# A change to a kernel

A Trainium2 kernel in raw Bass. Each change is traced through the code before it is run; then its result is given, and at the end why.

## The inputs

The reference program's inputs, by name, type and shape:

~~~text
x: float32 [8, 256, 256]
ctx_512: float32 [8, 120, 128]
L0_xattn_Wq: float32 [256, 256]
L0_xattn_bq: float32 [256]
L0_xattn_Wk: float32 [128, 256]
L0_xattn_bk: float32 [256]
L0_xattn_Wv: float32 [128, 256]
L0_xattn_bv: float32 [256]
L0_xattn_Wo: float32 [256, 256]
L0_xattn_bo: float32 [256]
L0_ffn_w_gate: float32 [1024, 256]
L0_ffn_w_up: float32 [1024, 256]
L0_ffn_w_down: float32 [256, 1024]
L1_xattn_ln1_g: float32 [256]
L1_xattn_ln1_b: float32 [256]
L1_xattn_ln2_g: float32 [256]
L1_xattn_ln2_b: float32 [256]
L1_xattn_a1_wq: float32 [16, 256, 32]
L1_xattn_a1_wk: float32 [16, 256, 32]
L1_xattn_a1_wv: float32 [16, 256, 32]
L1_xattn_a1_li1_w: float32 [512, 256]
L1_xattn_a1_li1_b: float32 [256]
L1_xattn_a1_lnx_g: float32 [256]
L1_xattn_a1_lnx_b: float32 [256]
L1_xattn_a1_lny_g: float32 [256]
L1_xattn_a1_lny_b: float32 [256]
L1_xattn_a1_ln3_g: float32 [256]
L1_xattn_a1_ln3_b: float32 [256]
L1_xattn_a1_li2_w: float32 [256, 1024]
L1_xattn_a1_li2_b: float32 [1024]
L1_xattn_a1_li3_w: float32 [1024, 256]
L1_xattn_a1_li3_b: float32 [256]
L1_xattn_a2_wq: float32 [16, 256, 32]
L1_xattn_a2_wk: float32 [16, 128, 32]
L1_xattn_a2_wv: float32 [16, 128, 32]
L1_xattn_a2_li1_w: float32 [512, 256]
L1_xattn_a2_li1_b: float32 [256]
L1_xattn_a2_lnx_g: float32 [256]
L1_xattn_a2_lnx_b: float32 [256]
L1_xattn_a2_lny_g: float32 [128]
L1_xattn_a2_lny_b: float32 [128]
L1_xattn_a2_ln3_g: float32 [256]
L1_xattn_a2_ln3_b: float32 [256]
L1_xattn_a2_li2_w: float32 [256, 1024]
L1_xattn_a2_li2_b: float32 [1024]
L1_xattn_a2_li3_w: float32 [1024, 256]
L1_xattn_a2_li3_b: float32 [256]
L1_ffn_W1: float32 [8, 256, 1024]
L1_ffn_W2: float32 [8, 1024, 256]
L1_ffn_Wg: float32 [256, 8]
L1_ffn_bg: float32 [8]
~~~

## The kernel

This version passes the check below. Parts that the changes do not touch are left out, as marked.

~~~python
from contextlib import ExitStack
import concourse.bass as bass
from concourse import mybir
F32 = mybir.dt.float32
BF16 = mybir.dt.bfloat16
F32R = mybir.dt.float32r
I32 = mybir.dt.int32
ALU = mybir.AluOpType
ACT = mybir.ActivationFunctionType
AX = mybir.AxisListType
P = 128
B, S, D = 8, 256, 256
# ... lines 13 to 15 left out
HD = HEADS * D1
INNER = 1024
E = 8
T = S // P
KC = D // P
HC = INNER // P
TILES = B * T
TOKENS = B * S
NP = B // 2
PT_TILES = 2 * T
PS = 2 * S
# ... lines 27 to 29 left out
EARLY_TILES = TILES - TILES // (B // 2)
# ... lines 31 to 35 left out
L0_UNITS, A1_UNITS, A2_UNITS = 2 * B, 4 * B, 2 * B
TOTAL_AT, ROUND_AT = 4, (6, 9, 12)
FIRST = {"L0": 0, "a1": L0_UNITS, "a2": L0_UNITS + A1_UNITS}
COUNT = {"L0": L0_UNITS, "a1": A1_UNITS, "a2": A2_UNITS}
def build(nc, ins, out):
    ctx = ExitStack()
    with ctx:
# ... lines 43 to 58 left out
        onehot = sb("onehot", [P, TILES + 1, E], BF16)
# ... lines 60 to 69 left out
        max_rows = layer("max_rows", [P, T, P])
# ... lines 71 to 84 left out
        BC = ["L0_xattn_bv", "L0_xattn_bo", "L1_xattn_ln1_g", "L1_xattn_ln1_b", "L1_xattn_ln2_g", "L1_xattn_ln2_b",
              "L1_xattn_a1_li1_b", "L1_xattn_a1_li3_b", "L1_xattn_a2_li1_b", "L1_xattn_a2_li3_b"]
        bvec = layer("bvec", [P, len(BC), D])
        x_all = sb("x_all", [P, TILES, D], F32, ctx, "right")
        y_all = sb("y_all", [P, TILES, D], F32, arena_mem, "right")
# ... lines 90 to 111 left out
        def bv(n, tiles=PT_TILES):
            return bvec[:, BC.index(n):BC.index(n) + 1, :].to_broadcast([P, tiles, D])
# ... lines 114 to 134 left out
        PT_SECOND = {"L0": view(r_a, 6400, [4, 2 * S]), "a1": view(r_w, 3072, [4, 2 * S]), "a2": view(r_k, 0, [4, 2 * S])}
# ... lines 136 to 152 left out
        QT = [view(r_q, 2048 * p, [4, PS]) for p in range(NP)]
        KT = [view(r_k, 2048 * p, [4, PS]) for p in range(NP)]
        V1 = [view(r_v, 2048 * p, [PT_TILES, HD]) for p in range(NP)]
# ... lines 156 to 170 left out
        LI = {"a1": dict(li1=view(r_w, 0, [4, D]), li2=view(r_w, 1024, [KC, INNER]), li3=view(r_w, 3072, [HC, D])),
              "a2": dict(li1=view(r_w, 0, [4, D]), li2=view(r_w, 1024, [KC, INNER]), li3=view(r_w, 3072, [HC, D]))}
        CTX_STATS, CTX_APPLY = (16, 17, 18, 19), (23, 24, 25, 26)
        MOVED_AT = 12
        LN_W = 80
        NMX, RS, AM, SC, SU, SGT, SUT, SD = 320, 336, 352, 356, 360, 364, 372, 380
        LG, EQ, LMX, IDX = 384, 416, 448, 452
        AM2, SC2, SU2 = 456, 458, 460
        def sa(at, n, rows=P):
            return small[0:rows, at:at + n]
        def li1_banks(p, a):
# ... lines 182 to 187 stand in the diff
            return ps[:, 4 * h + b, :] if n == 1 else ps[:, 4 * h + b:4 * h + b + n, :]
        def row_bank(j, n=1):
            return ps[:, j, :] if n == 1 else ps[:, j:j + n, :]
        def key_bank(j, n=1):
            return ps[:, 4 + j, :] if n == 1 else ps[:, 4 + j:4 + j + n, :]
        def max_bank():
            return key_bank(2)
        def out_width(n):
            return 2 * S if UNIT_OF[n][0] == "a2" else S
        def both_bank(x):
            return row_bank(2)[:, S * x:S * (x + 1)]
# ... lines 199 to 201 left out
        def sums_bank(n, x):
            at = S * x if UNIT_OF[n][0] == "a2" else 0
            return row_bank(3)[:, at:at + S]
# ... lines 205 to 218 left out
        tile_row = area.take(TILES * LATER).rearrange("p (t b) -> p t b", t=TILES)
# ... lines 220 to 237 left out
        ps = ctx.enter_context(nc.psum_tensor("ps", [P, 8, 512], F32))
        area_w = Area(r_w, 0, 5120)
        ROUTES = [Route(0, EARLY, EARLY_TILES, area, Area(flat_max, 0, T * P), Area(r_a, 9472, 10432)),
                  Route(EARLY, LATER, TILES, area_w, area_w, area_w)]
        def first_weights(b):
            return (b + 2) % W1_BUFS
        NAMES = ["x_loaded0", "x_loaded1", "x_loaded2", "x_loaded3", "x0_half", "xh0_half", "ctx_loaded", "w0_loaded", "pv_loaded", "bv0_loaded", "bv_loaded",
                 "q_loaded0", "q_loaded1", "q_loaded2", "wo_loaded", "moe_loaded", "a1_loaded", "li_a1_loaded", "a2_loaded",
                 "ctx2_loaded", "li_a2_loaded", "x5_stored", "x5h_stored",
                 "const_ready", "masks_ready", "sel_ready", "pvT_done", "pv_ready", "bkm_ready", "vm_zeroed",
# ... lines 248 to 254 stand in the diff
                 "li1_done", "xb_ready", "yb_ready", "xh3_ready", "x3T_done", "ft3_ready", "xhq_ready", "xqT_done", "ftq_ready",
                 "r_done", "r_ready", "dn_done", "y_ready", "cxh_ready", "cyT_done", "cyT_ready", "d_lid_ready",
                 "x5_last_stored", "x5h_last_stored", "x5_half", "chosen", "x5_ready", "dn_half", "xh_half", "xT_half", "fq_half", "logits_done", "lg_ready", "x_pre_ready"]
        w2_loaded = ctx.enter_context(nc.semaphore("w2_loaded"))
        sem = {n: layer_sems.enter_context(nc.semaphore(n)) for n in NAMES}
        ENAMES = ["ids_ready", "counts_done", "route_chain", "slots_ready", "lanes_ready", "ids_done", "experts_known",
                  "xhatT_done", "feat_ready", "h_done", "gelu_done", "out_done", "z_ready"]
        es = {n: ctx.enter_context(nc.semaphore("e_" + n)) for n in ENAMES}
        w1_loaded = [ctx.enter_context(nc.semaphore(f"w1_loaded{k}")) for k in range(W1_BUFS)]
        rows_loaded = [ctx.enter_context(nc.semaphore(f"rows_loaded{k}")) for k in range(ROWS)]
        scattered = [ctx.enter_context(nc.semaphore(f"scattered{k}")) for k in range(2)]
        UNIT_OF, TOTAL = {}, L0_UNITS + A1_UNITS + A2_UNITS
        for a in ("L0", "a1", "a2"):
            per = COUNT[a] // B
            for i in range(COUNT[a]):
                UNIT_OF[FIRST[a] + i] = (a, i // per, i % per)
        def queries(n, j, x, t=None):
            a, b, m = UNIT_OF[n]
            q = (QT0 if a == "L0" else QT)[b // 2][32 * j:32 * j + 32]
# ... lines 274 to 278 left out
        def keys(n, j, x=None):
            a, b, m = UNIT_OF[n]
            if a == "L0":
                k = KM0[32 * j:32 * j + 32]
                return k[:, 2 * m:2 * m + 2, b, :] if x is None else k[:, 2 * m + x, b, :]
            if a == "a1":
                k = KT[b // 2][32 * j:32 * j + 32]
# ... lines 286 to 288 left out
        def values(n, j, x):
            a, b, m = UNIT_OF[n]
            if a == "L0":
                return VM[0:KV, b, 4 * m + j, x, :]
            if a == "a1":
                return V1[b // 2][:, (b % 2) * T + 1 - x, (4 * m + j) * D1:(4 * m + j + 1) * D1]
            return V2[b][0:KV, (4 * (2 * m + x) + j) * D1:(4 * (2 * m + x) + j + 1) * D1]
        def attended_rows(n):
            a, b, m = UNIT_OF[n]
            q = slice((b % 2) * S, (b % 2 + 1) * S)
            if a == "a2":
                return QT[b // 2][:, 2 * m:2 * m + 2, q], OS[n % 2][:, 0, :].rearrange("p (x q) -> p x q", x=2), \
                    RT[n % 2].rearrange("p (x q) -> p x q", x=2)
            return (QT0 if a == "L0" else QT)[b // 2][:, m, q], OS[n % 2][:, 0, 0:S], RT[n % 2][:, 0:S]
        def weights_buf(n):
# ... lines 304 to 306 left out
            return PT_LATER if a == "a1" and n - FIRST["a1"] > MOVED_AT else PT_SECOND[a]
# ... lines 308 to 311 left out
        with nc.Block() as block:
            @block.sync
            def _(sp):
# ... lines 315 to 355 left out
                sp.wait_ge(sem["pv_done"], FIRST["a1"] + MOVED_AT)
# ... lines 357 to 362 left out
                sp.wait_ge(sem["pv_done"], TOTAL)
# ... lines 364 to 375 left out
                for p in range(NP - 1):
# ... lines 377 to 380 left out
                    if p == 1:
                        sp.wait_ge(sem["xb_ready"], 2 * NP)
                        sp.wait_ge(sem["x_pre_ready"], TILES)
# ... lines 384 to 399 left out
            def _(pool):
# ... lines 401 to 457 left out
                def scaled(n, count):
                    pool.wait_ge(sem["rt_ready"], count)
                    pool.wait_ge(sem["os_ready"], n - L0_UNITS + 1)
                    dst, o, r = attended_rows(n)
                    pool.tensor_tensor(dst, o, r, ALU.mult).then_inc(sem["oT_ready"], 1)
                def past_maxima(a, i):
                    if i < COUNT[a]:
                        pool.wait_ge(sem["max_ready"], FIRST[a] + i + 1)
                def divided(n):
                    pool.wait_ge(sem["rec_ready"], n + 1)
                    if n >= 2:
                        pool.wait_ge(sem["oT_ready"], n - 1)
                    heads = TL[n % 2].rearrange("p (x c) -> p x c", x=2)[:, :, 0:S].rearrange("p x (k c) -> p k x c", c=32)[:, :, :, 0:16]
                    rec = head_reciprocals(n).rearrange("p (k x o) -> p k x o", x=2, o=1).to_broadcast([P, S // 32, 2, 16])
                    pool.tensor_tensor(TN[n % 2].rearrange("p (k x d) -> p k x d", x=2, d=16), heads, rec, ALU.mult
                                       ).then_inc(sem["tn_ready"], 1)
                for i in range(L0_UNITS):
# ... lines 475 to 482 stand in the diff
                rstd()
                rstd()
                rstd(twice=True)
                rstd()
                rstd()
                rstd(twice=True)
                rstd()
                rstd(twice=True)
                rstd()
                rstd(twice=True)
                rstd()
                def causal(n, h):
                    pool.wait_ge(sem["exp_done"], 2 * n + (1 if h == 1 else 2))
                    for x in range(2):
# ... lines 497 to 500 left out
                        ins_.then_inc(sem["pm_ready"], 1)
                def add_li1(t, a):
                    pool.tensor_tensor(y_all[:, t, :], y_all[:, t, :], bvec[:, BC.index(f"L1_xattn_{a}_li1_b"), :], ALU.add
                                       ).then_inc(sem["y_li1_ready"], 1)
                n0 = FIRST["a1"]
                for i in range(A1_UNITS):
                    if i >= 1:
                        pool.wait_ge(sem["pv_done"], n0 + i)
                    causal(n0 + i, 1)
                    causal(n0 + i, 0)
# ... lines 511 to 519 left out
                    link(pool.tensor_tensor(Y[p], Y[p], XB["a1"][p % 2], ALU.add))
# ... lines 521 to 529 left out
                for t in range(TILES):
                    if t == TILES - 1:
                        rstd()
                    scaled(FIRST["a2"] + t, t + 1)
# ... lines 534 to 536 left out
                    pool.wait_ge(sem["y_li1_ready"], TILES + t + 1)
                    link(pool.tensor_tensor(x_all[:, t, :], x_all[:, t, :], y_all[:, t, :], ALU.add))
                    pool.tensor_tensor(x_all[:, t, :], x_all[:, t, :], bvec[:, BC.index("L1_xattn_a2_li3_b"), :], ALU.add
                                       ).then_inc(sem["x_pre_ready"], 1)
                for i in range(NP + 1):
# ... lines 542 to 547 left out
                        pool.tensor_tensor(X[i], X[i], XB["a2"][i % 2], ALU.add).then_inc(sem["yb_ready"], 1)
                    if 1 <= i < NP:
                        rstd()
                    if i == 1:
                        for o, pattern, base, step in ((number, [[P, LATER], [0, E]], 0, 0), (block_row, [[P, LATER]], 0, 0),
                                                       (lane_no, [[1, P]], 0, 0), (own_no, [[0, 1]], 0, 1),
                                                       (tile_row, [[P, TILES], [0, LATER]], -PAD_ID, 0)):
# ... lines 555 to 588 left out
            def _(dve):
# ... lines 590 to 592 left out
                    ins_.then_inc(sem["dve_chain"], 1)
                    chain += 1
                    dve.wait_ge(sem["dve_chain"], chain)
# ... lines 596 to 616 left out
                def gained_mean(tmp, src, k, n):
                    g = bvec[:, BC.index(f"L1_xattn_{n}_g"), :]
# ... lines 619 to 622 left out
                def gained_root(tmp, dst, k, n):
                    b = bvec[:, BC.index(f"L1_xattn_{n}_b"), :]
# ... lines 625 to 639 left out
                for p in range(NP):
# ... lines 641 to 661 left out
                        dve.wait_ge(sem["bv0_loaded"], 16)
                    dve.wait_ge(sem["kv0_done"], p + 1)
                    for par in range(2):
                        ins_ = dve.tensor_tensor(
                            VM[0:KV, 2 * p:2 * p + 2, :, par, par * D0:(par + 1) * D0],
                            ps[0:KV, 6, :].rearrange("p (b a k d) -> p b a k d", b=2, k=2, d=D0)[:, :, :, par, :],
                            bvec[0:KV, BC.index("L0_xattn_bv"), :].rearrange("p (o a k d) -> p o a k d", o=1, k=2, d=D0
                                                                             )[:, :, :, par, :].to_broadcast([KV, 2, 8, D0]),
                            ALU.add)
                    ins_.then_inc(sem["vm_ready"], 1)
                def maxima(n):
# ... lines 673 to 680 stand in the diff
                        ins_ = dve.tensor_reduce(nm.rearrange("p (j s) -> p j s", j=4)[:, j:j + count, :], src, AX.X, ALU.max, negate=True)
                        if j == 2:
                            ins_.then_inc(sem["half_max"], 1)
                    dve.wait_ge(sem["half_max"], n + 1)
                    step(ins_)
                    nm = nm.rearrange("p (j t s) -> p t j s", t=T, j=4)
                    m = MX.rearrange("p t (j s e) -> p t j s e", j=4, e=2)
                    high, low = m[:, :, :, 0:pp, 0], m[:, :, :, 0:pp, 1]
                    step(dve.tensor_copy(high.bitcast(F32R), nm))
                    dve.tensor_tensor(low, nm, high, ALU.subtract).then_inc(sem["max_ready"], 1)
                def inverted(n):
                    dve.wait_ge(sem["pv_done"], n + 1)
                    dve.transpose(TL[n % 2][:, 0:2 * S], row_bank(2)).then_inc(sem["sums_read"], 1)
                    dve.wait_ge(sem["sums_read"], n + 1)
                    sums = TL[n % 2][:, 16:2 * S - 16].rearrange("p (x c) -> p x c", x=2)[:, :, 0:S - 16:32]
# ... lines 696 to 702 stand in the diff
                    if UNIT_OF[n][0] == "a1":
                        spread_reciprocals(n)
                def spread_reciprocals(n):
                    a = UNIT_OF[n][0]
                    w = out_width(n)
                    rec = sa(RS, w // 32).rearrange("p (k o) -> p k o", o=1).to_broadcast([P, w // 32, 32])
                    if a == "a1":
                        step(dve.transpose(RT[0][:, 0:w], rec))
                    else:
                        if n >= 2:
                            dve.wait_ge(sem["oT_ready"], n - 1)
                        dve.transpose(RT[n % 2][:, 0:w], rec).then_inc(sem["rt_ready"], 1)
                def finish(n):
                    a = UNIT_OF[n][0]
                    if a == "L0":
                        dst, _, _ = attended_rows(n)
                        dve.wait_ge(sem["tn_ready"], n + 1)
                        dve.transpose(dst, TN[n % 2]).then_inc(sem["oT_ready"], 1)
                    if a == "a1":
                        dst, o, _ = attended_rows(n)
                        dve.wait_ge(sem["os_ready"], n - L0_UNITS + 1)
                        dve.tensor_tensor(dst, o, RT[0][:, 0:S], ALU.mult).then_inc(sem["oT_ready"], 1)
                    if a == "a2":
                        spread_reciprocals(n)
                        dve.wait_ge(sem["rt_ready"], n - FIRST["a2"] + 1)
                def attention(a, between, following):
                    count = COUNT[a]
                    for i in range(count + (3 if a == "L0" else 2)):
                        if i < count:
                            maxima(FIRST[a] + i)
                        if FIRST[a] + i == TOTAL_AT:
# ... lines 734 to 738 left out
                        if a == "L0":
                            if 2 <= i < count + 2:
# ... lines 741 to 743 left out
                        elif i >= 2:
                            normalise(FIRST[a] + i - 2)
                            finish(FIRST[a] + i - 2)
                        if i == count:
                            following()
                        if i <= count:
                            between(i)
                def rounding(i):
                    if i == 3:
                        dve.wait_ge(sem["bv_loaded"], 16 * (len(BC) - 1))
                        for n1, n3 in (("a1_li1_b", "a1_li3_b"), ("a2_li1_b", "a2_li3_b")):
                            n1, n3 = (bvec[:, BC.index("L1_xattn_" + n), :] for n in (n1, n3))
                            ins_ = dve.tensor_tensor(n3, n3, n1, ALU.subtract)
                        ins_.then_inc(sem["d_lid_ready"], 1)
                    if i - 1 in ROUND_AT:
                        k = ROUND_AT.index(i - 1)
# ... lines 760 to 798 left out
                def down_sum(p, i):
                    dve.wait_ge(sem["dn0_done"], PT_TILES * p + i + 1)
                    dve.scalar_tensor_tensor(X[p][:, i, :], ps[:, 4, (i % 2) * D:(i % 2 + 1) * D], sa(SD + i, 1), X[p][:, i, :],
                                             ALU.mult, ALU.add).then_inc(sem["x3_ready"], 1)
                def output_stats(p):
                    dve.wait_ge(sem["x3_ready"], PT_TILES * (p + 1))
# ... lines 805 to 820 left out
                attention("L0", rounding, front_first)
# ... lines 822 to 938 left out
                def context(i):
                    nonlocal norms, kc
                    if i in CTX_STATS:
                        k = CTX_STATS.index(i)
# ... lines 943 to 953 left out
                    if i in CTX_APPLY:
                        k = CTX_APPLY.index(i)
# ... lines 956 to 962 left out
                for i in range(NP + 1):
                    if 1 <= i < NP:
                        normed_sum(i, 0)
                    if i >= 1:
# ... lines 967 to 971 left out
                        ins_.then_inc(sem["y_ready"], 1)
                        dve.wait_ge(sem["y_ready"], p + 1)
# ... lines 974 to 1106 left out
            def _(act):
                def table(f):
                    act.activation(touched[:], neghalf[:, 0:1], f)
                act.wait_ge(sem["const_ready"], 1)
                act.activation(view(r_q, 0, [4096]).rearrange("p (a n) -> p a n", n=P),
                               onesf[:].rearrange("p (o n) -> p o n", o=1).to_broadcast([P, 32, P]), ACT.Copy
                               ).then_inc(sem["vm_zeroed"], 1)
                for p in range(NP):
                    act.wait_ge(sem["ctxT_done"], p + 1)
                    act.activation(CTT[:, PS_KV * p:PS_KV * (p + 1)], ps[:, 4, 0:PS_KV], ACT.Copy).then_inc(sem["ctxT_ready"], 1)
                    act.wait_ge(sem["xT_done"], p + 1)
                    act.activation(FTA[p % 2], ps[:, 0:2, :], ACT.Copy).then_inc(sem["ft_ready"], 1)
                    if p == 0:
                        act.wait_ge(sem["pvT_done"], 1)
                        act.activation(pvec[:], ps[:, 7, 0:ncol], ACT.Copy).then_inc(sem["pv_ready"], 1)
# ... lines 1122 to 1135 left out
                def max_copy(n):
                    act.wait_ge(sem["maxT_done"], n + 1)
                    act.activation(maxT[:], max_bank()[:, 0:S], ACT.Copy).then_inc(sem["maxT_ready"], 1)
                def exponentials(n):
                    nk = nkeys(n)
                    scale = float(D0) ** -0.5 if UNIT_OF[n][0] == "L0" else float(D1) ** -0.5
                    for h in (1, 0):
                        act.wait_ge(sem[f"z_done{h}"], 2 * n + 2)
                        act.activation(weights_buf(n)[0:nk, 2 * h:2 * h + 2, :], key_bank(2 * h, 2)[0:nk], ACT.Exp, scale=scale
                                       ).then_inc(sem["exp_done"], 1)
                def out_copy(n):
                    if n >= 2:
                        act.wait_ge(sem["oT_ready"], n - 1)
                    w = out_width(n)
                    act.wait_ge(sem["pv_done"], n + 1)
                    act.activation(OS[n % 2][:, 0, 0:w], row_bank(2)[:, 0:w], ACT.Copy).then_inc(sem["os_ready"], 1)
# ... lines 1152 to 1158 stand in the diff
                            out_copy(FIRST[a] + i - 1)
                def ternary(i):
                    if 1 <= i <= 3:
                        act.wait_ge(sem[f"q_loaded{i - 1}"], 16)
                        act.activation(tern[i - 1], raw[i - 1], ACT.Abs, accum_out=asum[:, i - 1:i]).then_inc(sem["wsum_ready"], 1)
                    if i + 1 in ROUND_AT:
                        k = ROUND_AT.index(i + 1)
                        act.wait_ge(sem["scale_ready"], 1)
                        act.activation(raw[k], raw[k], ACT.Identity, bias=magic[:], scale=scale_w[:, k:k + 1]).then_inc(sem["scaled"], 1)
                    if i - 1 in ROUND_AT:
                        k = ROUND_AT.index(i - 1)
                        act.wait_ge(sem["rounded"], k + 1)
                        act.activation(tern[k], raw[k], ACT.Identity, bias=neg_magic[:], scale=1.0).then_inc(sem["tern_ready"], 1)
                attention("L0", ternary)
                def weights_copy(k):
                    act.wait_ge(sem["ternT_done"], k + 1)
                    for i in range(KC):
                        rows = ps[:, TERN_BANK[k] + i, :].bitcast(BF16)
                        if k < 2:
                            ins_ = act.activation((wgT, wuT)[k][:, i, :], rows, ACT.Copy)
                        else:
                            ins_ = act.activation(wdT[:, :, i * P:(i + 1) * P], rows.rearrange("p (i o) -> p i o", i=HC), ACT.Copy)
                        ins_.then_inc(sem["ternT_ready"], 1)
                def input_copy(p):
                    act.wait_ge(sem["n1T_done"], p + 1)
                    act.activation(N1T, ps[:, 3 if p == 0 else 5, :].bitcast(BF16).rearrange("p (c s) -> p c s", c=KC), ACT.Copy
# ... lines 1185 to 1195 left out
                def whole_copy(p, i):
# ... lines 1197 to 1200 left out
                    act.activation(N2T[g % 2], ps[:, 5, :].bitcast(BF16).rearrange("p (c s) -> p c s", c=HC), ACT.Copy
                                   ).then_inc(sem["n2T_ready"], 1)
                def gained_copy(dst, src, g, b):
                    for m in range(KC):
                        ins_ = act.activation(dst[:, m, :], src[:, m, :], ACT.Identity, bias=pv(b, m), scale=pv(g, m))
                    return ins_
                def a1_input(p, e):
                    act.wait_ge(sem["c_xT_done"], p + 1)
                    if p >= 1:
                        act.wait_ge(sem["c_done"], 12 * (p - 1) + (4 if e == "x" else 12))
                    gained_copy(FTX if e == "x" else FTY, a1_rows(p), f"L1_xattn_a1_ln{e}_g", f"L1_xattn_a1_ln{e}_b"
# ... lines 1212 to 1218 stand in the diff
                input_copy(0)
                act.wait_ge(sem["oT_ready"], L0_UNITS)
                silu(0, 0, 0)
                silu(0, 0, 1)
                weights_copy(2)
                silu(0, 1, 0)
                silu(0, 1, 1)
                whole(0, 0)
                silu(0, 2, 0)
                silu(0, 2, 1)
                whole_copy(0, 0)
# ... lines 1230 to 1327 left out
                project_copy(2, 9)
                project_copy(2, 10)
                a1_input(3, "x")
                project_copy(2, 11)
                project_copy(3, 0)
                project_copy(3, 1)
                a1_input(3, "y")
                project_copy(3, 2)
                project_copy(3, 3)
                project_copy(3, 4)
# ... lines 1338 to 1348 stand in the diff
                    nonlocal pieces
                    pieces += 1
                    act.wait_ge(sem["r_done"], pieces)
                    return ps[:, 4 + (pieces - 1) % 2, :]
                def ff_inputs(p, at, a):
                    act.wait_ge(sem["x3T_done"], at + p + 1)
                    if p == 0:
                        act.wait_ge(sem["oT_ready"], FIRST[a] + COUNT[a])
                    gained_copy(FT3, ps[:, 2:4, :], f"L1_xattn_{a}_ln3_g", f"L1_xattn_{a}_ln3_b").then_inc(sem["ft3_ready"], 1)
                def hidden(a, ms=range(HC)):
# ... lines 1359 to 1366 left out
                def keys_copies(p):
                    for h in range(2):
                        src = piece_ready()
                        act.activation(KT2[p][:, 2 * h:2 * h + 2, :, :],
                                       src[:, 0:2 * PS_KV].rearrange("p (m b k) -> p m b k", m=2, b=2), ACT.Copy
                                       ).then_inc(sem["r_ready"], 1)
                def values_copies(p):
                    for b in range(2):
                        src = piece_ready()
                        act.activation(V2[2 * p + b][0:KV, :], src[0:KV, :], ACT.Copy).then_inc(sem["r_ready"], 1)
                for p in range(2):
                    keys_copies(p)
                    values_copies(p)
                table(ACT.Gelu)
                for i in range(1, NP + 2):
                    if i <= NP:
                        ff_inputs(i - 1, 0, "a1")
                        hidden("a1")
                    if i >= 2:
                        act.wait_ge(sem["xqT_done"], i - 1)
                        gained_copy(FTQ, ps[:, 2:4, :], "L1_xattn_a2_lnx_g", "L1_xattn_a2_lnx_b").then_inc(sem["ftq_ready"], 1)
                    if i == NP + 1:
# ... lines 1389 to 1401 stand in the diff
                    ff_inputs(i - 1, NP, "a2")
                    hidden("a2", range(HC if i < NP else 3))
                    if i >= 2:
                        act.wait_ge(sem["xqT_done"], NP + i - 1)
                        act.activation(FTQ, ps[:, 2:4, :], ACT.Copy).then_inc(sem["ftq_ready"], 1)
                hidden("a2", range(3, HC))
                table(ACT.Gelu_apprx_tanh)
                def features(b):
                    act.wait_ge(es["xhatT_done"], b + 1)
                    if b >= 2:
                        act.wait_ge(es["h_done"], 2 * (b - 1))
                    act.activation(FB[b % 2].rearrange("p c s -> p (c s)"), ps[:, 6, 0:KC * P], ACT.Copy
# ... lines 1414 to 1421 left out
                def last_copy(h):
# ... lines 1423 to 1425 left out
                    act.activation(FTQ[:, :, S * h:S * (h + 1)], last_rows(h), ACT.Copy).then_inc(sem["fq_half"], 1)
# ... lines 1427 to 1437 left out
            def _(pe):
# ... lines 1439 to 1486 left out
                def scores_of(n, strips, t):
                    a = UNIT_OF[n][0]
                    for j in strips:
                        o = row_bank(j)
                        if a == "a2":
                            for x in range(2):
                                at = 2 * KV * t + KV * x
                                ins_ = pe.matmul(o[:, at:at + KV], queries(n, j, x, t), keys(n, j, x), start=True, stop=True,
                                                 tile_position=(32 * j, 0))
                        else:
                            ins_ = pe.matmul(o[:, column(n, t)], queries(n, j, 0, t), keys(n, j), start=True, stop=True,
                                             tile_position=(32 * j, 0))
                        if t == 1:
                            ins_.then_inc(sem["s_done"], 1)
                def scores(n):
                    a = UNIT_OF[n][0]
                    scores_of(n, (0, 1), 0)
# ... lines 1504 to 1519 stand in the diff
                        pe.wait_ge(sem["exp_done"], 2 * (n - 1) + 1)
                    for t in range(T):
                        ins_ = pe.transpose(max_bank()[:, t * P:(t + 1) * P], MX[:, t, :], ident[:])
                    ins_.then_inc(sem["maxT_done"], 1)
                def key_scores(n, strips, x):
                    nk = nkeys(n)
                    for j in strips:
                        pe.matmul(key_bank(j)[0:nk, column(None, x)], keys(n, j, x), queries(n, j, x), start=(x == 0), stop=False,
                                  tile_position=(32 * j, 0))
                def shifts(n):
# ... lines 1530 to 1537 left out
                def keys_and_shifts(n):
                    if n > FIRST[UNIT_OF[n][0]]:
                        pe.wait_ge(sem["exp_done"], 2 * n)
                    key_scores(n, (0, 1), 0)
                    pe.wait_ge(sem["maxT_ready"], n + 1)
                    key_scores(n, (2, 3), 0)
                    key_scores(n, (2, 3, 0, 1), 1)
                    shifts(n)
                def weights_total():
                    pe.wait_ge(sem["wsum_ready"], 3)
                    pe.matmul(row_bank(0)[:, 0:3], onesf[:], asum[:], start=True, stop=True).then_inc(sem["wtot_done"], 1)
                    pe.wait_ge(sem["wtot_used"], 1)
                def weights_of(n, j, x):
                    return weights_buf(n)[0:nkeys(n), j, S * x:S * (x + 1)]
# ... lines 1552 to 1558 stand in the diff
                    p = PM[:, j, x, :] if masked else weights_of(n, j, x)[:, q0:q0 + P]
                    return pe.matmul(values_bank(n, x)[32 * j:32 * j + 32, q0:q0 + P], values(n, j, x), p, start=(x == 0),
                                     stop=masked, tile_position=(0, 32 * j))
                def weighted(n, j, x):
                    a = UNIT_OF[n][0]
                    return pe.matmul(values_bank(n, x)[32 * j:32 * j + 32, :], values(n, j, x), weights_of(n, j, x),
                                     start=(a == "a2" or x == 0), stop=(a == "a2" or x == 1), tile_position=(0, 32 * j))
                def both(n, j, x):
                    return pe.matmul(both_bank(x)[32 * j:32 * j + 32, :], values(n, j, x), weights_of(n, j, x), start=True, stop=True,
                                     tile_position=(0, 32 * j))
                def sums_and_values(n):
                    a = UNIT_OF[n][0]
                    pe.wait_ge(sem["exp_done"], 2 * n + 2)
                    if n + 2 < FIRST[a] + COUNT[a]:
                        pe.wait_ge(sem["half_max"], n + 3)
                    if n > FIRST[a]:
                        pe.wait_ge(sem["sums_read"], n)
                    if a == "L0":
                        for x in range(2):
                            for j in range(4):
                                ins_ = both(n, j, x)
                        ins_.then_inc(sem["pv_done"], 1)
                        return
                    if n > FIRST[a]:
# ... lines 1583 to 1589 stand in the diff
                        if a == "a1":
                            for q0 in (P, 0)[x:]:
                                for j in range(4):
                                    ins_ = causal_of(n, j, x, q0)
                        else:
# ... lines 1595 to 1613 stand in the diff
                            sums_and_values(n)
                def project_rows(o, src, w, chunks, tiles=range(PT_TILES)):
                    for t in tiles:
                        for c in range(chunks):
                            ins_ = pe.matmul(o[:, t // 2, (t % 2) * D:(t % 2 + 1) * D], src[:, c, t * P:(t + 1) * P], w[:, c, :],
                                             start=(c == 0), stop=(c == chunks - 1))
                    return ins_
                def output(p):
                    if p == 0:
                        pe.wait_ge(sem["wo_loaded"], 16)
                    elif p == 1:
# ... lines 1625 to 1627 left out
                    pe.wait_ge(sem["oT_ready"], 4 * p + 4)
# ... lines 1629 to 1664 left out
                def down(p, i):
                    g = PT_TILES * p + i
                    pe.wait_ge(sem["n2T_ready"], g + 1)
                    if g >= 1:
                        pe.wait_ge(sem["x3_ready"], g)
# ... lines 1670 to 1681 left out
                for p in range(NP):
# ... lines 1683 to 1691 left out
                    if p == NP - 1:
                        pe.wait_ge(sem["q0_ready"], NP - 1)
                        pe.wait_ge(sem["ft_ready"], NP)
                        scores(0)
# ... lines 1696 to 1699 left out
                pe.wait_ge(sem["vm_ready"], NP)
                pe.wait_ge(sem["sel_ready"], 1)
                attention("L0", first_banks_free, lambda: output(0))
                def a1_transposes(p):
                    pe.wait_ge(sem["c_xh_ready"], p + 1)
                    if p == NP - 1:
                        pe.wait_ge(sem["hh_done"], 2 * TILES)
                    elif p >= 1:
                        pe.wait_ge(sem["c_ready"], 12 * p)
                    else:
                        pe.wait_ge(sem["wo_used"], NP)
# ... lines 1711 to 1719 stand in the diff
                        pe.wait_ge(sem["c_ready"], n - 1)
                    for c in range(KC):
                        if k < 8:
                            w, x = (W1["wq"], FTX) if k < 4 else (W1["wk"], FTY)
                            ins_ = pe.matmul(o, w[:, c, m * P:(m + 1) * P], x[:, c, :], start=(c == 0), stop=(c == KC - 1))
                        else:
                            ins_ = pe.matmul(o, FTY[:, c, m * P:(m + 1) * P], W1["wv"][:, c, :], start=(c == 0), stop=(c == KC - 1))
                    ins_.then_inc(sem["c_done"], 1)
                ternary_transposes(0)
                output(1)
# ... lines 1730 to 1733 left out
                pe.wait_ge(sem["sums_read"], L0_UNITS)
# ... lines 1735 to 1843 left out
                project(2, 11)
                project(3, 0)
                project(3, 1)
                project(3, 2)
                project(3, 3)
                project(3, 4)
                project(3, 5)
                pe.wait_ge(sem["c_ftx_ready"], NP)
                pe.wait_ge(sem["c_fty_ready"], NP)
                scores(FIRST["a1"])
# ... lines 1854 to 1863 stand in the diff
                def piece():
                    nonlocal pieces
                    if pieces >= 2:
                        pe.wait_ge(sem["r_ready"], pieces - 1)
                    pieces += 1
                    return ps[:, 4 + (pieces - 1) % 2, :]
                def attended(p, a, tiles=range(PT_TILES)):
                    at = 0 if a == "a1" else NP
                    per = COUNT[a] // NP
                    if at + p >= 1 and not (a == "a2" and p == 1):
                        pe.wait_ge(sem["xb_ready"], at + p)
                    pe.wait_ge(sem["oT_ready"], FIRST[a] + per * (p + 1))
                    ins_ = project_rows(li1_banks(p, a), QT[p], LI[a]["li1"], HD // P, tiles)
                    if tiles[-1] == PT_TILES - 1:
                        ins_.then_inc(sem["li1_done"], 1)
                def ff_transposes(p, a):
                    pe.wait_ge(sem["xh3_ready"], (0 if a == "a1" else NP) + p + 1)
                    if p == 0:
                        pe.wait_ge(sem["os_ready"], FIRST[a] + COUNT[a] - L0_UNITS)
                        pe.wait_ge(sem["sums_read"], FIRST[a] + COUNT[a])
# ... lines 1884 to 1891 left out
                def ff_down(p, a, tiles=range(PT_TILES)):
                    if tiles[0] == 0:
                        if p >= 1:
                            pe.wait_ge(sem["y_ready" if a == "a1" else "x5_ready"], p)
# ... lines 1896 to 1932 left out
                for i in range(1, NP + 2):
# ... lines 1934 to 1941 left out
                        pe.wait_ge(sem["ft3_ready"], min(i, NP))
                        transpose_rows(ps[:, 2:4, :], XHQ).then_inc(sem["xqT_done"], 1)
                    if i <= NP:
                        ff_down(i - 1, "a1")
                    if i == NP + 1:
                        context_values(3)
                    if i >= 2:
                        pe.wait_ge(sem["ftq_ready"], i - 1)
                        if i == NP + 1:
                            pe.wait_ge(sem["xb_ready"], NP)
# ... lines 1952 to 1957 stand in the diff
                            ins_.then_inc(sem["r_done"], 1)
                    if i == NP:
                        context_keys(2)
                        context_values(2)
                        context_keys(3)
# ... lines 1963 to 1969 stand in the diff
                    for k, t in enumerate(tiles):
                        for c in range(KC):
                            ins_ = pe.matmul(o[:, k * E:(k + 1) * E], FTQ[:, c, t * P:(t + 1) * P], wg_moe[:, c, :],
                                             start=(c == 0), stop=(c == KC - 1))
                    return ins_
                def last_transposes(h):
                    pe.wait_ge(sem["xh_half"], h + 1)
                    for m in range(KC):
                        for k in range(2):
                            ins_ = pe.transpose(last_rows(h)[:, m, k * P:(k + 1) * P], XHQ[:, 2 * h + k, m * P:(m + 1) * P], ident[:])
# ... lines 1980 to 2062 left out
                ff_down(NP - 1, "a2", range(0, 2)).then_inc(sem["dn_half"], 1)
# ... lines 2064 to 2109 left out
~~~

## The check

Each version is built for the chip and then run in the instruction-level simulator with its race detector on. The run must end, and the outputs must be finite and agree with the reference within bounds. A version can fail by a data race, a semaphore race, a deadlock, NaN or inf, wrong values, a read of memory that it has not written, or a refusal by the build. The simulator fills memory that was never written with NaN and refuses most reads of bytes that still belong to an earlier tile.

## Change 1, to the kernel above

~~~diff
--- before.py
+++ after.py
@@ -182,6 +182,8 @@
             return ps[:, 6:8, :] if a == "a2" and p == 1 else ps[:, 0:2, :]
         def q0_bank(p, m):
             return 2 + m if p + 1 < NP else (4, 7)[m]
+        def project_bank(p, k):
+            return ps[:, (6 if p + 1 < NP else 4) + k % 2, :]
         def last_rows(h):
             return ps[:, 4 + h, :].rearrange("p (m s) -> p m s", m=KC)
         def bank(h, b, n=1):
@@ -248,7 +250,7 @@
                  "dve_chain", "pool_chain", "var_ready", "rstd_ready",
                  "ctxT_done", "ctxT_ready", "kv0_done", "km_ready", "vm_ready", "xh_ready", "xT_done", "ft_ready", "q0_done", "q0_ready",
                  "wsum_ready", "wtot_done", "wtot_used", "scale_ready", "scaled", "rounded", "tern_ready", "ternT_done", "ternT_ready",
-                 "s_done", "half_max", "max_ready", "maxT_done", "maxT_ready", "z_done0", "z_done1", "exp_done", "pm_ready", "pv_done", "sums_read", "rec_ready", "tn_ready", "os_ready", "rt_ready", "oT_ready",
+                 "s_done", "half_max", "max_ready", "maxT_done", "maxT_ready", "z_done0", "z_done1", "exp_done", "pm_ready", "sums_done", "pv_done", "sums_read", "rec_ready", "tn_ready", "os_ready", "rt_ready", "oT_ready",
                  "xbo_ready", "wo_done", "wo_used", "n1_ready", "n1T_done", "n1T_ready", "gu_done", "silu_done", "hh_done",
                  "hq_ready", "n2_ready", "n2T_done", "n2T_ready", "dn0_done", "x3_ready",
                  "c_xh_ready", "c_xT_done", "c_ftx_ready", "c_fty_ready", "c_done", "c_ready", "y_li1_ready",
@@ -475,8 +477,8 @@
                     if i == L0_UNITS - 1:
                         rstd()
                     divided(i)
-                    if i in (3, 7, 11, 13):
-                        p = (3, 7, 11, 13).index(i)
+                    if i in (2, 5, 8, 11):
+                        p = (2, 5, 8, 11).index(i)
                         pool.wait_ge(sem["xh_ready"], p + 1)
                         past_maxima("L0", i + 3)
                         pool.tensor_tensor(X[p], X[p], bv("L0_xattn_bo"), ALU.add).then_inc(sem["xbo_ready"], 1)
@@ -673,8 +675,8 @@
                     nk = nkeys(n)
                     pp = 1 if nk == P else 2
                     nm = sa(NMX, 8 * pp)
-                    for done, j, count in ((2, 2, 2), (4, 0, 2)):
-                        dve.wait_ge(sem["s_done"], 4 * n + done)
+                    dve.wait_ge(sem["s_done"], 4 * n + 4)
+                    for j, count in ((2, 2), (0, 2)):
                         src = row_bank(j, count)
                         src = src.rearrange("p j (s k) -> p j s k", s=2) if pp == 1 else \
                             src[:, :, 0:4 * KV].rearrange("p j (s k) -> p j s k", s=4)
@@ -696,7 +698,7 @@
                     dve.reciprocal(head_reciprocals(n).rearrange("p (k x) -> p x k", x=2), sums).then_inc(sem["rec_ready"], 1)
                 def normalise(n):
                     w = out_width(n)
-                    dve.wait_ge(sem["pv_done"], n + 1)
+                    dve.wait_ge(sem["sums_done"], n - L0_UNITS + 1)
                     dve.transpose(TS[:, 0:w], row_bank(3)[:, 0:w]).then_inc(sem["sums_read"], 1)
                     dve.wait_ge(sem["sums_read"], n + 1)
                     step(dve.reciprocal(sa(RS, w // 32), TS[:, 0:w].rearrange("p (k d) -> p k d", d=32)[:, :, 0]))
@@ -1152,7 +1154,8 @@
                 def attention(a, between):
                     for i in range(COUNT[a] + 1):
                         if i < COUNT[a]:
-                            max_copy(FIRST[a] + i)
+                            if a == "L0" or i >= 1:
+                                max_copy(FIRST[a] + i)
                             between(i)
                             exponentials(FIRST[a] + i)
                         if i >= 1 and a != "L0":
@@ -1212,7 +1215,7 @@
                                 ).then_inc(sem[f"c_ft{e}_ready"], 1)
                 def project_copy(p, k):
                     act.wait_ge(sem["c_done"], 12 * p + k + 1)
-                    act.activation((QT, KT, V1)[k // 4][p][:, k % 4, :], ps[:, 6 + (12 * p + k) % 2, :], ACT.Copy).then_inc(sem["c_ready"], 1)
+                    act.activation((QT, KT, V1)[k // 4][p][:, k % 4, :], project_bank(p, k), ACT.Copy).then_inc(sem["c_ready"], 1)
                 table(ACT.Silu)
                 weights_copy(0)
                 weights_copy(1)
@@ -1338,11 +1341,12 @@
                 project_copy(3, 5)
                 project_copy(3, 6)
                 project_copy(3, 7)
+                table(ACT.Exp)
                 project_copy(3, 8)
+                max_copy(FIRST["a1"])
                 project_copy(3, 9)
                 project_copy(3, 10)
                 project_copy(3, 11)
-                table(ACT.Exp)
                 attention("a1", lambda i: None)
                 pieces = 0
                 def piece_ready():
@@ -1389,13 +1393,16 @@
                         values_copies(3)
                     if i >= 2:
                         for m in range(4):
+                            if i == NP + 1 and m == 1:
+                                table(ACT.Exp)
+                            if i == NP + 1 and m == 2:
+                                max_copy(FIRST["a2"])
                             src = piece_ready()
                             act.activation(QT[i - 2][:, m, :], src, ACT.Copy).then_inc(sem["r_ready"], 1)
                     if i == NP:
                         keys_copies(2)
                         values_copies(2)
                         keys_copies(3)
-                table(ACT.Exp)
                 attention("a2", lambda i: None)
                 table(ACT.Gelu)
                 for i in range(1, NP + 1):
@@ -1504,16 +1511,15 @@
                     if n >= FIRST[a] + 3:
                         if a == "L0":
                             scores_of(n, (3,), 0)
-                            pe.wait_ge(sem["sums_read"], n - 2)
-                            scores_of(n, (2,), 0)
-                        else:
+                        pe.wait_ge(sem["sums_read"], n - 2)
+                        if a != "L0":
+                            scores_of(n, (3,), 0)
+                        if a != "L0":
                             pe.wait_ge(sem["os_ready"], n - 2 - L0_UNITS)
-                            scores_of(n, (2,), 0)
-                            pe.wait_ge(sem["sums_read"], n - 2)
-                            scores_of(n, (3,), 0)
+                        scores_of(n, (2,), 0)
                     else:
                         scores_of(n, (2, 3), 0)
-                    scores_of(n, (2, 3, 0, 1), 1)
+                    scores_of(n, (0, 1, 3, 2), 1)
                 def max_transposes(n):
                     pe.wait_ge(sem["max_ready"], n + 1)
                     if n > FIRST[UNIT_OF[n][0]]:
@@ -1552,7 +1558,7 @@
                 def sum_of(n, j, x):
                     a = UNIT_OF[n][0]
                     ones = onesf[0:nkeys(n), 0:32]
-                    pe.matmul(sums_bank(n, x)[32 * j:32 * j + 32, :], ones, weights_of(n, j, x),
+                    return pe.matmul(sums_bank(n, x)[32 * j:32 * j + 32, :], ones, weights_of(n, j, x),
                               start=(a == "a2" or x == 0), stop=(a == "a2" or x == 1), tile_position=(0, 32 * j))
                 def causal_of(n, j, x, q0):
                     masked = q0 == P * (1 - x)
@@ -1583,7 +1589,8 @@
                         pe.wait_ge(sem["os_ready"], n - L0_UNITS)
                     for x in range(2):
                         for j in range(4):
-                            sum_of(n, j, x)
+                            ins_ = sum_of(n, j, x)
+                    ins_.then_inc(sem["sums_done"], 1)
                     if a == "a1":
                         pe.wait_ge(sem["pm_ready"], 4 * (n - FIRST[a] + 1))
                     for x in range(2):
@@ -1595,19 +1602,27 @@
                             for j in range(4):
                                 ins_ = weighted(n, j, x)
                     ins_.then_inc(sem["pv_done"], 1)
+                def second_scores(n):
+                    max_transposes(n)
+                    scores(n + 1)
                 def attention(a, banks_free, following):
                     n0, n1 = FIRST[a], FIRST[a] + COUNT[a]
                     for n in range(n0 - 1, n1):
-                        if n + 1 < n1:
+                        begun = n == n0 - 1 and a != "L0"
+                        third = n == n0 and a != "L0"
+                        if n + 1 < n1 and not begun:
                             max_transposes(n + 1)
                         if n + 1 == TOTAL_AT:
                             weights_total()
-                        if n + 2 < n1:
+                        if n + 2 < n1 and not begun and not third:
                             scores(n + 2)
                         if n == n0 - 1:
                             banks_free()
                         if n + 1 < n1:
                             keys_and_shifts(n + 1)
+                        if begun:
+                            pe.wait_ge(sem["max_ready"], n0 + 2)
+                            scores(n0 + 2)
                         if n == n1 - 1:
                             following()
                         if n >= n0:
@@ -1711,9 +1726,11 @@
                     transpose_rows(a1_rows(p), XHC).then_inc(sem["c_xT_done"], 1)
                 def project(p, k):
                     n, m = 12 * p + k, k % 4
-                    o = ps[:, 6 + n % 2, :]
+                    o = project_bank(p, k)
                     if k == 0:
                         pe.wait_ge(sem["c_ftx_ready"], p + 1)
+                        if p == NP - 1:
+                            pe.wait_ge(sem["x3_ready"], TILES)
                     if k == (4 if p == NP - 1 else 0):
                         pe.wait_ge(sem["c_fty_ready"], p + 1)
                     if n >= 2:
@@ -1854,10 +1871,10 @@
                 project(3, 6)
                 project(3, 7)
                 project(3, 8)
+                second_scores(FIRST["a1"])
                 project(3, 9)
                 project(3, 10)
                 project(3, 11)
-                pe.wait_ge(sem["c_ready"], 12 * NP - 1)
                 def values_copied():
                     pe.wait_ge(sem["c_ready"], 12 * NP)
                 pieces = 0
@@ -1952,6 +1969,9 @@
                             pe.wait_ge(sem["r_ready"], pieces)
                             scores(FIRST["a2"])
                         for m in range(4):
+                            if i == NP + 1 and m == 2:
+                                pe.wait_ge(sem["y_ready"], NP)
+                                second_scores(FIRST["a2"])
                             o = piece()
                             for c in range(KC):
                                 ins_ = pe.matmul(o, W2["wq"][:, c, m * P:(m + 1) * P], FTQ[:, c, :], start=(c == 0), stop=(c == KC - 1))
@@ -1963,7 +1983,6 @@
                 last_query = pieces
                 def queries_copied():
                     pe.wait_ge(sem["r_ready"], last_query)
-                pe.wait_ge(sem["y_ready"], NP)
                 attention("a2", queries_copied, lambda: first_attended("a2"))
                 pe.wait_ge(sem["moe_loaded"], 32)
                 def gate(o, tiles):
~~~

### Trace

1. Hunks in order.
   - `project_bank(p, k)`: PSUM banks 6/7 for pairs 0 to 2, banks 4/5 for pair 3.
   - New semaphore `sums_done`.
   - Pool's `bo` add into `X[p]` moves to L0 units 2, 5, 8, 11.
   - `maxima` waits once for `s_done` at `4 * n + 4`.
   - `normalise` waits `sums_done` instead of `pv_done`.
   - ACT `attention` skips the first `max_copy` of a1 and a2. That copy goes after `project_copy(3, 8)` and before the m = 2 query copy. Each `table(ACT.Exp)` moves earlier.
   - `scores`: waits reordered for later units, and the second-half strip order becomes (0, 1, 3, 2).
   - `sum_of` returns its instruction, and the last one increments `sums_done`.
   - PE `attention` gets `second_scores`, `begun` and `third`.
   - `project` gains a wait on `x3_ready`. The waits for `c_ready` at `12 * NP - 1` and for `y_ready` before a2 are dropped or moved.

2. Constants: NP = 4, TILES = 16, 16/32/16 units, FIRST a1 = 16, FIRST a2 = 48.

3. Pool `bo` add. Is `L0_xattn_bo` loaded by unit 2? `past_maxima("L0", 5)` waits `max_ready` >= 6, so maxima(5) has finished. DVE's `rounding(3)` waits `bv_loaded` 144 at iteration 3, before maxima(5). Could that stall DVE? Whether `finish` lags by two or three units, reaching maxima(5) needs at most `tn_ready` 3, and `divided(2)` is issued just before the wait. For i = 11 the target is unit 14 < 16. This closes.

4. `maxima` waits. Each strip adds one to `s_done` at t == 1, four per unit, so `4 * n + 4` is the complete unit whatever the strip order. DVE now reads no bank before PE has finished all four. PE's next write into banks 0 and 1 comes after a `max_ready` wait. This closes.

5. `sums_done`. Each a1 or a2 unit increments it once: unit 16 gives 1, unit 63 gives 48, matching `n - L0_UNITS + 1`. Can DVE transpose `row_bank(3)` while PE writes values? Values go to bank 2 (the `out_copy` source), sums to bank 3. The Trainium skill's PSUM page puts collisions within one bank and quadrant, so different banks are safe. PE's next sums wait `sums_read` >= n. `finish` for a1 still waits `os_ready`, which follows `pv_done`. This closes.

6. Banks 4 and 5 for pair 3. Bank 4 was the `down_sum` bank; the new wait `x3_ready` >= 16 covers DVE's last read. Bank 5 fed `N2T`; `down` waits `n2T_ready`, whose last count is 16. The definition of `a1_rows(3)` is left out, so its banks cannot be confirmed from a printed line. `project(3, 1)` still waits `c_ready` >= 36, so both earlier project banks are drained by then.

7. `second_scores(16)`, between `project(3, 8)` and `project(3, 9)`. `max_transposes(16)` writes bank 6. The last project use of bank 6 is (2, 10), copied at `c_ready` 35, and `project(3, 8)` (n = 44) waited 43. ACT does `project_copy(3, 8)` and then `max_copy(16)`, while PE does `project(3, 8)` and then the transposes, so the two agree. `project(3, 9)` needs `c_ready` 44, which is copy (3, 7), ahead of `max_copy`. `scores(17)` reads pair 0 and follows `max_ready` 17. This closes.

8. Banks 4 to 7 before `keys_and_shifts(16)`: `values_copied` waits `c_ready` 48, and strips (2, 3) wait `maxT_ready` 17. This closes.

9. PE `attention("a1")` by hand.
   - n = 15: `begun` is true. `max_transposes(16)` and the scores call are skipped. `banks_free` and `keys_and_shifts(16)` run. Then come `pe.wait_ge(sem["max_ready"], n0 + 2)`, value 18, and `scores(18)`.
   - n = 16: `max_transposes(17)`, which waits `max_ready` 18 and `exp_done` 33. `third` suppresses scores. Then come `keys_and_shifts(17)` and `sums_and_values(16)`.
   - n = 17: `max_transposes(18)`, `scores(19)`, and so on, the old order.

   So `scores(18)` now precedes `max_transposes(17)`. The row banks are safe: `max_ready` 18 says maxima(17) has read them, and `sums_and_values(16)` comes later.

10. Is the operand of `max_transposes(17)` still intact? It reads `MX[:, t, :]` for both t. MX is indexed by tile t, not by unit, and `maxima` writes the same MX through `m = MX.rearrange("p t (j s e) -> p t j s e", j=4, e=2)`. The same partitions and columns `0:pp` are written for every a1 unit, and the printed uses have no parity index. The matching allocation `max_rows`, `[P, T, P]`, has no second copy.

11. What keeps maxima(18) from overwriting unit 17's rows? The whole body of `maxima` is printed. Its waits are `s_done` at 76, its own `half_max`, and the `dve_chain` steps. None names `maxT_done` or `maxT_ready`. In the old order `s_done` did the work: `scores(n)` stood behind `max_transposes(n - 1)` on PE. The Trainium skill's TensorE page says matmuls start and complete in program order, so 4n + 4 proved that MX had been read. For n = 18 that proof is gone, since `s_done` reaches 76 before `max_transposes(17)` is issued.

12. Does DVE wait elsewhere? At DVE iteration i = 2, `maxima(18)` comes first and `normalise(16)` after it. The remaining predecessors are maxima(16), maxima(17) and `between(0)`, `between(1)`. The a1 `between` argument is left out. The printed `context` acts at i = 16 to 19 and 23 to 26, which suggests no wait here. PE meanwhile waits for the first exponential of unit 16. DVE therefore has both halves free to run: the write of unit 18's `high` and `low`, and PE's read of unit 17. The wait for `max_ready` 18 orders the read only after write 17, not before write 18.

13. Could it be harmless? A shift taken from another unit's maxima might cancel in the softmax, so values need not go wrong at once. The conflicting SBUF access remains, and the race detector looks for exactly that.

14. a2 repeats the pattern. `second_scores(48)` runs at m == 2 after `y_ready` 4, with pieces in banks 4/5 and the maxima in bank 6. `max_copy(48)` sits before the m = 2 copy on ACT, which agrees. Then `scores(50)` precedes `max_transposes(49)`, and maxima(50) can overwrite MX in the same way.

15. L0 has `begun` and `third` false, so its order is unchanged. For later a1 and a2 units, `scores(n)` waits `sums_read` before strip 3 and `os_ready` before strip 2, each guarding the bank it writes. No deadlock is visible.

16. Forecast. Semaphore counts, banks and the early copies close as far as printed. The first fault is at the start of a1: DVE's maxima(18) writes MX with nothing ordering it after PE's `max_transposes(17)`, and a2 repeats it. A data race on SBUF is expected. Wrong shifts are a weaker alternative, and the remaining doubt is the unseen a1 `between`.

Verdict before the run: it fails with a data race (chance of passing: 7 in 100).

### Result

The version failed with a data race.

~~~text
RaceCondition: Single-core race (core 0)
WRITE(max_rows) without proper synchronization with prior op READ(max_rows) which is PE instruction #1285, but this WRITE is only synchronized with PE instructions through #1284.
Prior Instruction I-6722 :  PE Matmult wait:S[exp_done]>=33 out=[dt.float32@ps_set+3072:[[4096, 128], [1, 128]]] in=[dt.float32@ident_set:[[128, 128], [1, 128]], dt.float32@max_rows_set:[[256, 128], [1, 128]]] start_tensor_calc=True stop_tensor_calc=True is_transpose=True tile_size=(128, 128) tile_position=(0, 0) 
Current Instruction I-2291 : DVE TensorCopy wait:S[dve_chain]>=131 out=[dt.float32r@max_rows_set:[[256, 128], [32, 8]]] in=[dt.float32@small_set+320:[[512, 128], [1, 2], [2, 4]]]  update:S[dve_chain]++1
~~~

## Trying a fix

Steps 11 and 12 found this fault: the DVE `TensorCopy` into `max_rows` is `high` of maxima(18), and the PE read waiting `exp_done` >= 33 is `max_transposes(17)`. Maxima(n) needs `maxT_done` >= n before either `MX` write; waiting there keeps the early `scores(n0 + 2)`, in a2 too.

~~~diff
--- before.py
+++ after.py
@@ -689,4 +689,6 @@
                     m = MX.rearrange("p t (j s e) -> p t j s e", j=4, e=2)
                     high, low = m[:, :, :, 0:pp, 0], m[:, :, :, 0:pp, 1]
+                    if n >= 1:
+                        dve.wait_ge(sem["maxT_done"], n)
                     step(dve.tensor_copy(high.bitcast(F32R), nm))
                     dve.tensor_tensor(low, nm, high, ALU.subtract).then_inc(sem["max_ready"], 1)
~~~

Each unit adds one to `maxT_done`, so count n means unit n - 1 has been transposed, and both writes follow the wait. The next increment needs `max_ready` n + 1, so it comes after the wait. For n = 18 PE needs only `exp_done` 33 and `max_ready` 18, neither held by maxima(18), and `half_max` 19 is raised before the wait. No cycle appears. A second fault in left-out lines, such as the banks of the early a2 work, remains possible. Chance of passing: 77 in 100.

The patched version passed the check.

The patched version passed the simulator's check, and was not run on a chip. The patch cures the fault: both `MX` writes now follow the transposes of the unit before, at a1 and at a2. It keeps the early `scores(n0 + 2)`; only DVE's write for unit 18 waits for `max_transposes(17)`, and its reads of the scores do not. Issuing `scores(n0 + 2)` after `max_transposes(n0 + 1)` on PE is another place to mend, but takes back part of the change.

## Why change 1 failed

The rule, from the code and the message, is that a rewrite of the single `MX` must be ordered after PE's last read of it. In the passing kernel, `max_transposes(n + 1)` stood before `scores(n + 2)` on PE, so the `s_done` count proved that read done.

A chip is exposed too: its engines synchronise only through semaphores, so unit 17 could be transposed from unit 18's maxima. Whether outputs would move was not run.

The trace in hindsight. The forecast was right. Steps 9 to 12 decided it, and they hold.

Step 12 rested on the left-out a1 `between`; the result settles that nothing there orders the write. Step 10 took MX to be `max_rows`, which the message confirms. Step 6 left `a1_rows(3)` open and step 3 relied on left-out L0 lines; the patched version keeps those edits and drew no complaint in the simulator.

Step 14's second instance, maxima(50) over `max_transposes(49)`, was not reported by the failing run. The patched version orders it by the same wait, at `maxT_done` >= 50.

To carry over. When a change issues a producer's next work ahead of the read of a single shared buffer, check whether the writer's wait on that producer was also its only proof that the read had finished; if so, the write needs another order after the read, such as a wait on a semaphore that the read raises.
